# A change to a kernel

A Trainium2 kernel in raw Bass. Each change is traced through the code before it is run; then its result is given, and at the end why.

## The inputs

The reference program's inputs, by name, type and shape:

~~~text
x: float32 [1250, 768]
src: int32 [20000]
dst: int32 [20000]
edge_type_34: int32 [20000]
L0_gnn_W1: float32 [768, 768]
L0_gnn_b1: float32 [768]
L0_gnn_W2: float32 [768, 768]
L0_gnn_b2: float32 [768]
L1_gnn_W_rel: float32 [34, 768, 768]
L1_gnn_W_root: float32 [768, 768]
L1_gnn_b_rgcn: float32 [768]
L1_gnn_W_gcn: float32 [768, 768]
L1_gnn_b_gcn: float32 [768]
L2_gnn_W1: float32 [768, 768]
L2_gnn_att_src1: float32 [768]
L2_gnn_att_dst1: float32 [768]
L2_gnn_b1: float32 [768]
L2_gnn_W2: float32 [768, 768]
L2_gnn_att_src2: float32 [768]
L2_gnn_att_dst2: float32 [768]
L2_gnn_b2: float32 [768]
L3_gnn_W: float32 [768, 768]
L3_gnn_b: float32 [768]
~~~

## The kernel

This version passes the check below. Parts that the changes do not touch are left out, as marked.

~~~python
from contextlib import ExitStack
import concourse.bass as bass
from concourse import mybir
P = 128
F32 = mybir.dt.float32
F32R = mybir.dt.float32r
I32 = mybir.dt.int32
U16 = mybir.dt.uint16
BF16 = mybir.dt.bfloat16
ALU = mybir.AluOpType
ACT = mybir.ActivationFunctionType
AX = mybir.AxisListType
ds = bass.ds
FAR = 1.0e30
EPS = 1.0e-5
SLOPE = 0.2
HIGH_EXACT = 4096
QUAD = 4
class EdgeSems:
    def __init__(self, sem):
        self.pads = sem("pre_pads")
        self.const = sem("pre_const")
# ... lines 23 to 25 left out
        self.floats = sem("pre_floats")
# ... lines 27 to 40 left out
        self.chain = sem("pre_chain")
# ... lines 42 to 54 left out
        self.dinv = sem("adj_dinv")
        self.chain = sem("adj_chain")
class NormSems:
    def __init__(self, sem):
        self.stat = sem("ln0_stat")
        self.root = sem("ln0_root")
        self.norm = sem("ln0_norm")
        self.act = sem("ln0_act")
        self.chain = sem("ln0_chain")
# ... lines 64 to 78 left out
    def __init__(self, sem):
        self.bias = sem("sum_bias")
        self.copied = sem("sum_copied")
        self.turned = sem("sum_turned")
        self.high = sem("sum_high")
        self.low = sem("sum_low")
        self.mm = sem("sum_mm")
        self.yhigh = sem("sum_yhigh")
        self.ylow = sem("sum_ylow")
        self.ymm = sem("sum_ymm")
        self.ofree = sem("sum_ofree")
# ... lines 90 to 98 left out
        self.clip = sem(f"{name}_clip")
        self.exp = sem(f"{name}_exp")
        self.mask = sem(f"{name}_mask")
        self.chain = sem(f"{name}_chain")
        self.kept = sem(f"{name}_kept")
class Transform:
    def __init__(self, sems, first, tiles):
        self.copied, self.turned, self.high, self.low, self.mm, self.ohigh, self.ofree = sems
        self.first, self.last = first, first + tiles
# ... lines 108 to 110 left out
        self.first, self.last = first, first + tiles
# ... lines 112 to 122 left out
def gnn_stack(nc, A, out):
    x, src, dst, rel = A["x"], A["src"], A["dst"], A["edge_type_34"]
    N, D = x.shape
    E = src.shape[0]
    NR = A["L1_gnn_W_rel"].shape[0]
    KB = D // P
    KG = KB // 2
    HF = D // 2
    NT = -(-N // P)
    NP = NT * P
    EC = -(-E // P)
    ECP = -(-(EC + QUAD - 1) // QUAD) * QUAD
    EFULL = E // P
    ELAST = E - EFULL * P
    CH = NR + (E - 1) // P
    CH += CH % 2
    RC = CH + 1
    YROWS = ECP * P + P
    LASTROWS = N - (NT - 1) * P
    assert D % (2 * P) == 0 and NT % 2 == 0 and NR % 2 == 0 and KB == 6 and ELAST > 0
    x_state = nc.dram_tensor("x_state", (NP, D), F32).ap()
    h_table = nc.dram_tensor("h_table", (NP, D), F32).ap()
    records = nc.dram_tensor("records", (P * RC, 2), I32).ap()
    messages = nc.dram_tensor("messages", (YROWS, D), F32).ap()
    inv_table = nc.dram_tensor("inv_table", (NP * NR, 1), F32).ap()
    with ExitStack() as ctx:
        def sb(name, shape, dt):
            return ctx.enter_context(nc.sbuf_tensor(name, shape, dt))
        def sem(name):
            return ctx.enter_context(nc.semaphore(name))
        adj = sb("adj", [P, NT, NP], U16)
        h_act = sb("h_act", [P, NT, D], F32)
        xw = sb("xw", [P, 2, NT, D], F32R)
        w_a = sb("w_a", [P, 2, KB, D], F32R)
        w_raw = sb("w_raw", [P, KB, D], F32)
        agg_w = sb("agg_w", [P, 2, NT, P], F32R)[:]
        h_t = sb("h_t", [P, 2, KB, P], F32R)
        rows = sb("rows", [P, 4, D], F32)
        bias = rows[:, 3, :]
        iota_n = sb("iota_n", [P, NP], U16)
        ident = sb("ident", [P, P], F32)
        ones = sb("ones", [P, P], F32)
        ident_bf = sb("ident_bf", [P, P], BF16)
        ones_r = sb("ones_r", [P, 2], F32R)
        consts = sb("consts", [P, 3], F32)
        node_of = sb("node_of", [P, NT], F32)
        edge = sb("edge", [P, 3, ECP], F32)
        rec_out = sb("rec_out", [P, ECP, 3], I32)
        rec_in = sb("rec_in", [P, RC + 2, 2], I32)
        rec_stage = sb("rec_stage", [P, 4, 3], I32)
# ... lines 173 to 182 left out
        dinv = sb("dinv", [P, NT], F32)
# ... lines 184 to 186 left out
        stats = sb("stats", [P, 2, 6], F32)
        mv = sb("mv", [P, 5], F32)
# ... lines 189 to 191 left out
        n_small = NR + 6
        small = bias[:, 0:8 * n_small].rearrange("p (a n) -> p a n", a=8)
        smalli = bias[:, 8 * n_small:10 * n_small].bitcast(I32).rearrange("p (a n) -> p a n", a=2)
        inv_cnt = bias[:, 10 * n_small:10 * n_small + NT * NR].rearrange("p (t r) -> p t r", t=NT)
        w_b = xw[:].rearrange("p a t d -> p (a t d)")[:, 0:2 * KB * D].rearrange("p (a k d) -> p a k d", a=2, k=KB)
        w_slot = [w_a[:], w_b]
        y_part = xw[:, :, 0:QUAD, :]
        h_flat = h_act[:].rearrange("p t d -> p (t d)")
        rows_flat = rows[:].rearrange("p a d -> p (a d)")
        raw_flat = w_raw[:].rearrange("p k d -> p (k d)")
        n_eq = NR * ECP
        run_count = h_flat[:, 0:n_eq]
        eq_rel = raw_flat[:, 0:n_eq // 2].bitcast(BF16)
# ... lines 205 to 209 left out
        logit = [rows_flat[:, g * (NP // 2):(g + 1) * (NP // 2)].rearrange("p (s d) -> p s d", d=P) for g in range(2)]
# ... lines 211 to 214 left out
        xtile = rows[:, 2, :]
        att_rows = [xtile, bias]
        def x_place(n, u):
            return xtile if n in ("L2a", "L2b") else rows[:, u, :]
        def x_count(n, t, u):
            return t * 8 + (16 - 8 * u + ("", "L0b", "L1", "L3").index(n) * 8 * NT)
        self_hot = rows_flat[:, NP:NP + (NP + NR) // 2].bitcast(BF16)
        diag = rows_flat[:, NP:NP + 2 * P]
        zero_rows = agg_flat[:, 0:3 * D].rearrange("p (r d) -> p r d", d=D)
        stage_a = rows_flat[:, 0:3 * P].bitcast(I32).rearrange("p (a n) -> p a n", a=3)
        stage_b = rows_flat[0:32, 3 * P:6 * P].bitcast(I32).rearrange("p (a n) -> p a n", a=3)
        float_a = rows_flat[:, 6 * P:9 * P].rearrange("p (a n) -> p a n", a=3)
        float_b = rows_flat[0:32, 9 * P:12 * P].rearrange("p (a n) -> p a n", a=3)
# ... lines 228 to 233 left out
        before = h_flat[:, work0 + 3 * ECP:work0 + 3 * ECP + P]
        ps = ctx.enter_context(nc.psum_tensor("ps", [P, 8, 512], F32))
        ps_flat = ps[:].rearrange("p b n -> p (b n)")
        turn_bank = (0, 1, 6)
        def turn_out(k):
            return ps[:, turn_bank[k // 2], (k % 2) * P:(k % 2 + 1) * P]
        def turn_group(g):
            return ps[:, turn_bank[g], 0:2 * P]
        def acc_out(u):
            return ps[:, 2 + 2 * u:4 + 2 * u, 0:HF]
        def halves(ap):
            return ap.rearrange("p (h n) -> p h n", h=2)
        LIST = ["L0a", "L0b"] + ["rel"] * NR + ["root", "L1", "L2a", "L2b", "L3"]
# ... lines 247 to 250 left out
        pre = EdgeSems(sem)
# ... lines 252 to 257 left out
        C = AdjSems(sem)
        LN = NormSems(sem)
        STAGES = ("L0a", "L0b", "L1", "L2a", "L2b", "L3")
        t_sems = [sem(f"t_{n}") for n in ("copied", "turned", "high", "low", "mm", "ohigh", "ofree")]
        g_sems = [sem(f"g_{n}") for n in ("high", "low", "mm", "ofree")]
        RESID = ("L0b", "L1", "L2b", "L3")
        T = {n: Transform(t_sems, i * NT, NT) for i, n in enumerate(STAGES)}
        G = {n: Aggregation(sem, "g" + n, g_sems, i * NT, NT, n in RESID, n != "L3", n in ("L2a", "L2b"))
             for i, n in enumerate(STAGES)}
        S = {n: ScoreSems(sem, "s" + n) for n in ("L2a", "L2b")}
        R = RelSems(sem)
        y_store = [sem(f"y_store{u}") for u in range(2)]
        Q = SumSems(sem)
        y_land = [sem(f"y_land{b}") for b in range(QUAD)]
        block = ctx.enter_context(nc.Block())
        BIAS = {"L0a": "L0_gnn_b1", "L0b": "L0_gnn_b2", "L1": "L1_gnn_b_gcn", "L2a": "L2_gnn_b1", "L2b": "L2_gnn_b2",
                "L3": "L3_gnn_b"}
        DENSE = {"L0a": "L0_gnn_W1", "L0b": "L0_gnn_W2", "root": "L1_gnn_W_root", "L1": "L1_gnn_W_gcn",
                 "L2a": "L2_gnn_W1", "L2b": "L2_gnn_W2", "L3": "L3_gnn_W"}
        QMAX = NT * (ECP // QUAD)
        BH = NT // 2
        def tile_pairs(eng, body):
            with eng.Fori(0, NT // 2 - 1) as i:
                for u in range(2):
                    body(2 * i + u, u, True, True)
            body(NT - 2, 0, True, False)
            body(NT - 1, 1, False, False)
        def bounds(eng, table, at, hi):
            return (eng.value_load(table[0:1, ds(at, 1)], min_val=0, max_val=hi),
                    eng.value_load(table[0:1, ds(at + 1, 1)], min_val=0, max_val=hi))
        def quads(eng, t):
            q0, q1 = bounds(eng, ctl_quad, t, QMAX)
            return q0, q1, eng.value_load(ctl_col[0:1, ds(t, 1)], min_val=0, max_val=EC - 1)
        def column(c0, q, q0, k, last=ECP - 1):
            return nc.s_assert_within(c0 + q * QUAD + k - q0 * QUAD, 0, last,
                                      skip_runtime_bounds_check_because="a tile's quads end within the padded columns")
        def each_tile(eng, body):
            with eng.Fori(0, NT - 1) as t:
                body(t, True)
            body(NT - 1, False)
        def tile_rows(ap, t):
            return ap[:, ds(t, 1), :].rearrange("p a d -> p (a d)")
        def score_row(t, which):
            return ps_flat[:, ds(t % 2 * (6 * 512) + which * 512, P)]
        @block.sync
        def _(sp):
# ... lines 304 to 322 left out
            def half_weights(h, w):
                sp.dma_start(w_raw[:, 3 * h:3 * h + 3, :], w[3 * h * P:3 * (h + 1) * P, :].rearrange("(k p) d -> p k d", p=P))\
                  .then_inc(w_land[h], 16)
            def dense_weights(n, w):
                for h in range(2):
                    sp.wait_ge(w_low, 2 * n - 1 + h)
                    half_weights(h, w)
            def bias_row(name, signal, after, count):
                sp.wait_ge(after, count)
                sp.dma_start(bias, A[name].rearrange("(a d) -> a d", a=1).broadcast_to([P, D])).then_inc(signal, 16)
# ... lines 333 to 406 left out
            for n, last, nxt in (("L2a", "L1", "L2b"), ("L2b", "L2a", "L3")):
                sp.wait_ge(G[last].ofree, G[last].last + 2)
                if n == "L2a":
                    sp.wait_ge(G[last].norm, NT)
                for k, part in enumerate(("src", "dst")):
                    a = A[f"L2_gnn_att_{part}{1 if n == 'L2a' else 2}"]
# ... lines 413 to 423 left out
        def _(pool):
            pool.memset(stage_b, -1).then_inc(pre.pads, 1)
            pool.memset(agg_f, 0.0).then_inc(pre.zeros, 1)
            pool.memset(ident[:], 0.0).then_inc(pre.const, 1)
            pool.memset(before[:], 1.0).then_inc(pre.const, 1)
            pool.memset(ones[:], 1.0).then_inc(pre.const, 1)
            pool.memset(ones_r[:].bitcast(F32), 1.0).then_inc(pre.const, 1)
            pool.memset(consts[:, 0:1], EPS).then_inc(pre.const, 1)
            pool.memset(consts[:, 1:2], FAR).then_inc(pre.const, 1)
            pool.iota(consts[:, 2:3], pattern=[[1, 1]], base=CH, channel_multiplier=RC,
                      allow_small_or_imprecise_dtypes=True).then_inc(pre.const, 1)
            pool.iota(iota_n[:], pattern=[[1, NP]], base=0, channel_multiplier=0,
                      allow_small_or_imprecise_dtypes=True).then_inc(pre.const, 1)
            pool.iota(node_of[:], pattern=[[P, NT]], base=0, channel_multiplier=1,
                      allow_small_or_imprecise_dtypes=True).then_inc(pre.const, 1)
            pool.iota(col_no, pattern=[[1, ECP]], base=0, channel_multiplier=0,
                      allow_small_or_imprecise_dtypes=True).then_inc(pre.const, 1)
            pool.iota(col_up, pattern=[[1, ECP]], base=1, channel_multiplier=0,
                      allow_small_or_imprecise_dtypes=True).then_inc(pre.const, 1)
            pool.iota(col_down, pattern=[[-1, ECP]], base=ECP, channel_multiplier=0,
                      allow_small_or_imprecise_dtypes=True).then_inc(pre.const, 1)
            pool.memset(w_index[:], 0).then_inc(pre.const, 1)
            pool.wait_ge(pre.const, 13)
            pool.affine_select(out=ident[:], in_=ident[:], compare_op=ALU.not_equal, fill=1.0, base=0,
                               pattern=[[-1, P]], channel_multiplier=1).then_inc(pre.const, 1)
            pool.affine_select(out=before[:], in_=before[:], compare_op=ALU.is_gt, fill=0.0, base=0,
                               pattern=[[1, P]], channel_multiplier=-1).then_inc(pre.const, 1)
            pool.memset(rec_in[:, :, 0:1], 0).then_inc(pre.const, 1)
            pool.iota(rec_in[:, :, 1:2], pattern=[[0, RC + 2], [1, 1]], base=ECP * P, channel_multiplier=1).then_inc(pre.const, 1)
            pool.iota(rec_out[:, :, 2:3], pattern=[[P, ECP], [1, 1]], base=0, channel_multiplier=1).then_inc(pre.const, 1)
            pool.wait_ge(pre.const, 18)
            pool.sem_inc(pre.filled, 1)
            pool.wait_ge(pre.recs, 16)
            pool.wait_ge(pre.rec_ready, 1)
            def put(j, k, turn):
                pool.wait_ge(rec_slot[k], 16 * turn)
                pool.sem_inc(turn_taken, 1)
                pool.tensor_copy(rec_stage[:, k, :], rec_out[:, ds(j, 1), :].rearrange("p a w -> p (a w)"))\
                    .then_inc(pre.rec_copy, 1)
                pool.wait_ge(pre.rec_copy, j + 1)
                pool.sem_inc(turn_taken, 1)
                pool.indirect_dma_start(out=records, out_offset=bass.IndirectOffsetOnAxis(rec_stage[:, k, 0:1], 0),
                                        in_=rec_stage[:, k, 1:3], in_offset=None).then_inc(rec_slot[k], 16)
            with pool.Fori(0, (EC - 1) // 4) as i:
                for k in range(4):
# ... lines 469 to 478 left out
            def gather(c, copied):
                pool.tensor_copy(gather_at, rec_in[:, ds(c, 1), 0:1].rearrange("p a w -> p (a w)")).then_inc(R.addr, 1)
                pool.tensor_copy(w_at, w_index[:, ds(c, 1)]).then_inc(R.addr, 1)
                pool.wait_ge(R.addr, copied)
                pool.sem_inc(turn_taken, 1)
                pool.indirect_dma_start(out=rows[:, 1, :], out_offset=None, in_=h_table,
                                        in_offset=bass.IndirectOffsetOnAxis(gather_at, 0)).then_inc(R.got, 16)
                pool.indirect_dma_start(out=w_got, out_offset=None, in_=inv_table,
                                        in_offset=bass.IndirectOffsetOnAxis(w_at, 0)).then_inc(R.wgot, 16)
            def keep(c):
                pool.wait_ge(R.wgot, c * 16 + 16)
                pool.sem_inc(turn_taken, 1)
                pool.tensor_copy(w_edge[:, ds(c, 1)], w_got).then_inc(R.wkept, 1)
                pool.wait_ge(R.wkept, c + 1)
                pool.sem_inc(turn_taken, 1)
                pool.wait_ge(R.copied, c + 1)
                pool.sem_inc(turn_taken, 1)
# ... lines 496 to 519 left out
        def _(act):
            def split_high(n, slot, after, count):
                act.wait_ge(after, count)
                for h in range(2):
                    act.wait_ge(w_land[h], n * 16 + 16)
                    act.activation(w_slot[slot][:, 0, 3 * h:3 * h + 3, :], w_raw[:, 3 * h:3 * h + 3, :], ACT.Copy)\
                       .then_inc(w_high, 1)
            def turn_high(s, t, busy):
                for g in range(KG):
                    act.wait_ge(s.turned, KG * t + (g + 1))
                    if busy:
                        act.wait_ge(s.mm, KG * t + (g + 1 - KG))
                    act.activation(h_t[:, 0, 2 * g:2 * g + 2, :], turn_group(g).rearrange("p (k n) -> p k n", k=2), ACT.Copy)\
                       .then_inc(s.high, 1)
            def transform(n):
                s = T[n]
                turn_high(s, s.first, False)
                def one(t, u, more, _):
                    if more:
                        turn_high(s, t + (s.first + 1), True)
                    act.wait_ge(s.mm, KG * t + KG * (s.first + 1))
                    act.activation(halves(tile_rows(xw[:, 0], t)), acc_out(u), ACT.Copy,
                                   scale=dinv[:, ds(t, 1)] if n not in S else 1.0).then_inc(s.ohigh, 1)
                    if n in S:
                        act.wait_ge(S[n].kept, t + 1)
                        act.wait_ge(S[n].best, 2 * t)
                        for k in range(2):
                            act.activation(pen[:, k, :], adj[:, ds(t, 1), k * (NP // 2):(k + 1) * (NP // 2)]
                                           .rearrange("p a n -> p (a n)"), ACT.Relu,
                                           bias=consts[:, 1:2], scale=-FAR).then_inc(S[n].pen, 1)
                tile_pairs(act, one)
            def root_and_relu(s, t, root):
                if root:
                    act.wait_ge(s.stat, t + 1)
                    act.activation(mv[:, 2:3], mv[:, 1:2], ACT.Sqrt, bias=consts[:, 0:1]).then_inc(s.root, 1)
                act.wait_ge(s.norm, t + 1)
                act.activation(tile_rows(h_act, t), tile_rows(h_act, t), ACT.Relu).then_inc(s.act, 1)
            def agg_gcn(n):
                g = G[n]
                def high(t, busy):
                    for k in range(2):
                        if busy:
                            act.wait_ge(g.mm, 2 * t + (2 * g.first + k - 1))
                        act.activation(agg_w[:, 0, BH * k:BH * (k + 1), :], adj[:, BH * k:BH * (k + 1), ds(t * P, P)], ACT.Copy)\
                           .then_inc(g.high, 1)
                high(0, False)
                def one(t, u, more, _):
                    if more:
                        high(t + 1, True)
                    if n != "L3":
                        root_and_relu(g, t, n in RESID)
                tile_pairs(act, one)
            def agg_gat(n, following):
                g, s = G[n], S[n]
                def weights(t, busy):
                    act.wait_ge(s.row, t + 1)
                    for k in range(2):
                        if busy:
                            act.wait_ge(g.low, 2 * t + (2 * g.first + k - 1))
                        for b in range(BH):
                            ins = act.activation(logit[k][:, b, :], score_row(t, 0), ACT.Identity,
                                                 bias=att_s[:, BH * k + b:BH * k + b + 1])
                        ins.then_inc(s.z, 1)
                    for k in range(2):
                        act.wait_ge(s.clip, 2 * t + (k + 1))
                        act.activation(logit[k], logit[k], ACT.Exp).then_inc(s.exp, 1)
                    for k in range(2):
                        act.wait_ge(s.mask, 2 * t + (k + 1))
                        if busy:
                            act.wait_ge(g.mm, 2 * t + (2 * g.first + k - 1))
                        act.activation(agg_w[:, 0, BH * k:BH * (k + 1), :], logit[k], ACT.Copy).then_inc(g.high, 1)
                act.wait_ge(s.turned, 1)
                weights(0, False)
                split_high(w_no[following], 0, T[n].mm, KG * T[n].last)
                def one(t, u, more, _):
                    if more:
                        weights(t + 1, True)
                    root_and_relu(g, t, n in RESID)
                tile_pairs(act, one)
            act.wait_ge(pre.tile_ctl, 2)
            act.wait_ge(pre.const, 18)
            with act.Fori(0, NT) as t:
                q1 = act.value_load(ctl_quad[0:1, ds(t + 1, 1)], min_val=0, max_val=QMAX)
                act.wait_ge(C.mm, q1 * QUAD + 2)
                act.wait_ge(C.turned, t)
                act.activation(adj_t, ps_flat[:, 0:NP], ACT.Copy, accum_out=deg[:, ds(t, 1)]).then_inc(C.evac, 1)
                act.wait_ge(C.turned, t + 1)
                act.activation(adj[:, :, ds(t * P, P)], ps_flat[:, 3 * 512:3 * 512 + NP].rearrange("p (s d) -> p s d", d=P),
                               ACT.Copy).then_inc(C.copied, 1)
            act.wait_ge(C.evac, NT)
            act.activation(small[:, 7, 0:NT], deg[:], ACT.Sqrt).then_inc(C.root, 1)
# ... lines 611 to 632 left out
            def root_high(t):
                for g in range(KG):
                    act.wait_ge(Q.turned, KG * t + (g + 1))
                    act.wait_ge(Q.mm, KG * t)
                    act.activation(h_t[:, 0, 2 * g:2 * g + 2, :], turn_group(g).rearrange("p (k n) -> p k n", k=2), ACT.Copy)\
                       .then_inc(Q.high, 1)
            def sum_tile(t, more):
                q0, q1, c0 = quads(act, t)
                with act.Fori(q0, q1) as q:
                    for k in range(QUAD):
                        act.wait_ge(y_land[k], q * 16 + 16)
                        act.wait_ge(Q.ymm, q * QUAD + (k + 1))
                        j = column(c0, q, q0, k)
                        act.activation(y_part[:, 0, k, :], w_raw[:, k, :], ACT.Copy,
                                       scale=w_edge[:, ds(j, 1)]).then_inc(Q.yhigh, 1)
                if more:
                    root_high(t + 1)
# ... lines 650 to 662 left out
        def _(dve):
            done = [0]
            def link(ins):
                done[0] += 1
                ins.then_inc(pre.chain, 1)
                dve.wait_ge(pre.chain, done[0])
            def split_low(n, slot):
                for h in range(2):
                    dve.wait_ge(w_high, n * 2 + (h + 1))
                    w = w_slot[slot]
                    dve.tensor_tensor(w[:, 1, 3 * h:3 * h + 3, :], w_raw[:, 3 * h:3 * h + 3, :],
                                      w[:, 0, 3 * h:3 * h + 3, :].bitcast(F32), ALU.subtract).then_inc(w_low, 1)
            def turn_low(s, t):
                for g in range(KG):
                    dve.wait_ge(s.high, KG * t + (g + 1))
                    dve.tensor_tensor(h_t[:, 1, 2 * g:2 * g + 2, :], turn_group(g).rearrange("p (k n) -> p k n", k=2),
                                      h_t[:, 0, 2 * g:2 * g + 2, :].bitcast(F32), ALU.subtract).then_inc(s.low, 1)
            def transform(n):
                s = T[n]
                def copy(t, u):
                    dve.tensor_copy(rows[:, u, :], tile_rows(h_act, t)).then_inc(s.copied, 1)
                copy(0, 0)
                copy(1, 1)
                turn_low(s, s.first)
                if n in S:
                    dve.memset(low_best, 4.0 * FAR).then_inc(S[n].kept, 1)
                    dve.wait_ge(S[n].att_row, 32)
                def one(t, u, more, two):
                    if more:
                        turn_low(s, t + (s.first + 1))
                    if two:
                        dve.wait_ge(s.turned, KG * t + KG * (s.first + 1))
                        copy(t + 2, u)
                    dve.wait_ge(s.ohigh, t + (s.first + 1))
                    ins = dve.scalar_tensor_tensor(
                        halves(tile_rows(xw[:, 1], t)), acc_out(u), 1.0 if n in S else dinv[:, ds(t, 1)],
                        halves(tile_rows(xw[:, 0], t).bitcast(F32)), ALU.mult, ALU.subtract)
                    if n in S:
                        dve.wait_ge(S[n].kept, t + 1)
                        dve.sem_inc(turn_taken, 1)
                        for k in range(2):
                            ins = dve.tensor_tensor_reduce(halves(att_junk[k]), acc_out(u), halves(att_rows[k]),
                                                           1.0, 0.0, ALU.mult, ALU.add, att_two[:, k, :])
                    ins.then_inc(s.ofree, 1)
                    if n in S:
                        dve.wait_ge(s.ofree, t + (s.first + 3))
                        dve.tensor_copy(att[:, :, ds(t, 1)], att_two[:]).then_inc(S[n].kept, 1)
                        dve.wait_ge(S[n].kept, t + 2)
                        dve.wait_ge(S[n].best, 2 * t)
                        for k in range(2):
                            at = slice(k * (NP // 2), (k + 1) * (NP // 2))
                            dve.wait_ge(S[n].pen, 2 * t + (k + 1))
                            dve.scalar_tensor_tensor(low_best[:, at], pen[:, k, :], att_s[:, ds(t, 1)], low_best[:, at],
                                                     ALU.subtract, ALU.min).then_inc(S[n].best, 1)
                if n == STAGES[0]:
                    dve.sem_inc(s.ofree, 2)
                tile_pairs(dve, one)
            def normalize(s, t, xtile, wait_chain):
                dve.bn_stats(stats[:, 0, :], xtile[:, 0:HF])
                dve.bn_stats(stats[:, 1, :], xtile[:, HF:D]).then_inc(s.chain, 1)
                dve.wait_ge(s.chain, wait_chain + 1)
                dve.sem_inc(turn_taken, 1)
                dve.bn_aggr(mv[:, 0:2], stats[:].rearrange("p a b -> p (a b)")).then_inc(s.stat, 1)
                dve.wait_ge(s.root, t + 1)
                dve.reciprocal(mv[:, 3:4], mv[:, 2:3]).then_inc(s.chain, 1)
                dve.wait_ge(s.chain, wait_chain + 2)
                dve.wait_ge(s.stat, t + 1)
                dve.tensor_scalar(tile_rows(h_act, t), xtile, mv[:, 0:1], mv[:, 3:4], ALU.subtract, ALU.mult)\
                   .then_inc(s.norm, 1)
            def finish(n, t, u):
                g = G[n]
                dve.wait_ge(g.mm, 2 * t + 2 * (g.first + 1))
                scale = dinv[:, ds(t, 1)]
                if n in S:
                    dve.reciprocal(mv[:, 4:5], ps[:, 2 + 2 * u, HF:HF + 1]).then_inc(g.chain, 1)
                    dve.wait_ge(g.chain, (3 * t if n in RESID else t) + 1)
                    scale = mv[:, 4:5]
                ins = dve.scalar_tensor_tensor(halves(tile_rows(h_act, t)), acc_out(u), scale, halves(bias),
                                               ALU.mult, ALU.add)
                ins.then_inc(g.ofree, 1)
                if n not in RESID:
                    dve.wait_ge(g.ofree, t + (g.first + 3))
                    dve.sem_inc(g.norm, 1)
                    return
                dve.wait_ge(g.ofree, t + (g.first + 3))
                if n in S:
                    dve.wait_ge(g.xin, t * 16 + 16)
                else:
                    dve.wait_ge(x_land[u], x_count(n, t, u))
                xtile = x_place(n, u)
                dve.tensor_tensor(xtile, xtile, tile_rows(h_act, t), ALU.add).then_inc(g.xadd, 1)
                if n != "L3":
                    dve.wait_ge(g.xadd, t + 1)
                    normalize(g, t, xtile, 3 * t + 1 if n in S else 2 * t)
            def agg_gcn(n):
                g = G[n]
                def low(t):
                    for k in range(2):
                        dve.wait_ge(g.high, 2 * t + (2 * g.first + k + 1))
                        b = slice(BH * k, BH * (k + 1))
                        dve.tensor_tensor(agg_w[:, 1, b, :], adj[:, b, ds(t * P, P)], agg_f[:, 0, b, :], ALU.subtract)\
                           .then_inc(g.low, 1)
                low(0)
                if n == STAGES[0]:
                    dve.sem_inc(g.ofree, 2)
                dve.wait_ge(g.bias, 16)
                def one(t, u, more, _):
                    if more:
                        low(t + 1)
                    finish(n, t, u)
                tile_pairs(dve, one)
            def agg_gat(n, following):
                g, s = G[n], S[n]
                dve.wait_ge(s.turned, 1)
                link(dve.tensor_reduce(seg_max[:, 0, :], ps_flat[:, 0:NP].rearrange("p (t s) -> p t s", s=P), AX.X, ALU.min))
                link(dve.tensor_tensor(seg_max[:, 0, :], att_d, seg_max[:, 0, :], ALU.subtract))
                link(dve.scalar_tensor_tensor(seg_max[:, 1, :], seg_max[:, 0, :], SLOPE, seg_max[:, 0, :], ALU.mult, ALU.max))
                def diagonals(t):
                    dve.tensor_scalar(diag[:, 0:P], ident[:], att_d[:, ds(t, 1)], None, ALU.mult)
                    dve.tensor_scalar(diag[:, P:2 * P], ident[:], seg_max[:, 1, ds(t, 1)], None, ALU.mult).then_inc(s.diag, 1)
                def weights(t):
                    for k in range(2):
                        dve.wait_ge(s.z, 2 * t + (k + 1))
                        dve.scalar_tensor_tensor(logit[k], logit[k], SLOPE, logit[k], ALU.mult, ALU.max).then_inc(s.chain, 1)
                    for k in range(2):
                        dve.wait_ge(s.chain, 4 * t + (k + 1))
                        dve.tensor_tensor(logit[k], logit[k], score_row(t, 1).unsqueeze(1).broadcast_to([P, BH, P]),
                                          ALU.subtract).then_inc(s.chain, 1)
                    for k in range(2):
                        dve.wait_ge(s.chain, 4 * t + (k + 3))
                        dve.tensor_scalar(logit[k], logit[k], 0.0, None, ALU.min).then_inc(s.clip, 1)
                    for k in range(2):
                        dve.wait_ge(s.exp, 2 * t + (k + 1))
                        dve.tensor_tensor(logit[k], logit[k], adj[:, BH * k:BH * (k + 1), ds(t * P, P)], ALU.mult)\
                           .then_inc(s.mask, 1)
                    for k in range(2):
                        dve.wait_ge(g.high, 2 * t + (2 * g.first + k + 1))
                        b = slice(BH * k, BH * (k + 1))
                        dve.tensor_tensor(agg_w[:, 1, b, :], logit[k], agg_f[:, 0, b, :], ALU.subtract).then_inc(g.low, 1)
                diagonals(0)
                weights(0)
                dve.wait_ge(s.row, 1)
                diagonals(1)
                split_low(w_no[following], 0)
                dve.wait_ge(g.bias, 16)
                def one(t, u, more, two):
                    if more:
                        weights(t + 1)
                    if two:
                        dve.wait_ge(s.row, t + 2)
                        diagonals(t + 2)
                    finish(n, t, u)
                tile_pairs(dve, one)
            dve.wait_ge(pre.const, 18)
            dve.tensor_copy(ident_bf[:], ident[:]).then_inc(pre.floats, 1)
            dve.wait_ge(pre.rows, 48)
            dve.tensor_copy(float_a, stage_a).then_inc(pre.floats, 1)
            dve.wait_ge(pre.rows2, 96)
            dve.tensor_copy(float_b, stage_b).then_inc(pre.floats, 1)
            dve.wait_ge(pre.turned, 1)
            dve.tensor_copy(edge[:, :, 0:P], ps[:, 0, 0:3 * P].rearrange("p (a n) -> p a n", a=3))
# ... lines 824 to 834 left out
            dve.wait_ge(pre.extremes_turned, 1)
            dve.tensor_reduce(small[0:2 * NT, 1, 0:1], ps[0:2 * NT, 2, 0:P], AX.X, ALU.max).then_inc(pre.best, 1)
            dve.wait_ge(pre.row, 1)
            up, down = ps[0:1, 3, 0:NT], ps[0:1, 3, NT:2 * NT]
# ... lines 839 to 929 left out
            def first_norm(t, u, more, _):
                dve.wait_ge(x_land[u], x_count("", t, u))
                normalize(LN, t, rows[:, 1 + u, :], 2 * t)
# ... lines 933 to 941 left out
            def copy_rows(c):
                dve.wait_ge(R.turned, KG * c)
                dve.wait_ge(R.got, 16 * c + 16)
                dve.tensor_copy(rows[:, 0, :], rows[:, 1, :]).then_inc(R.copied, 1)
# ... lines 946 to 965 left out
            def sum_tile(t, more):
# ... lines 967 to 970 left out
                with dve.Fori(q0, q1) as q:
                    for k in range(QUAD):
                        j = column(c0, q, q0, k)
                        dve.wait_ge(Q.ymm, q * QUAD + (k + 1))
                        dve.tensor_scalar(agg_w[:, 0, k, :], iota_n[:, ds(t * P, P)], edge[:, 1, ds(j, 1)], None, ALU.is_equal)
                        dve.wait_ge(Q.yhigh, q * QUAD + (k + 1))
                        dve.scalar_tensor_tensor(y_part[:, 1, k, :], w_raw[:, k, :], w_edge[:, ds(j, 1)],
                                                 y_part[:, 0, k, :].bitcast(F32), ALU.mult, ALU.subtract).then_inc(Q.ylow, 1)
                if more:
                    turn_low(Q, t + 1)
                dve.wait_ge(Q.ymm, q1 * QUAD + QUAD)
                dve.tensor_tensor(halves(tile_rows(h_act, t)), ps[:, ds(t % 2 * 2 + 2, 2), 0:HF], halves(bias), ALU.add)\
                   .then_inc(Q.ofree, 1)
            each_tile(dve, sum_tile)
            dve.wait_ge(Q.ofree, NT + 2)
            split_low(w_no["L1"], 0)
            transform("L1")
            split_low(w_no["L2a"], 0)
            agg_gcn("L1")
            dve.wait_ge(G["L1"].act, NT)
            dve.wait_ge(G["L1"].xout, 16 * NT)
            transform("L2a")
            agg_gat("L2a", "L2b")
            dve.wait_ge(G["L2a"].act, NT)
            transform("L2b")
            agg_gat("L2b", "L3")
            dve.wait_ge(G["L2b"].act, NT)
            transform("L3")
            agg_gcn("L3")
        @block.tensor
        def _(pe):
            def turn(s, tile):
                for g in range(KG):
                    for k in (2 * g, 2 * g + 1):
                        ins = pe.transpose(turn_out(k), tile[:, k * P:(k + 1) * P], ident[:])
                    ins.then_inc(s.turned, 1)
            def products(s, t, g, w, acc, stop):
                pe.wait_ge(s.low, KG * t + (g + 1))
                for k in (2 * g, 2 * g + 1):
                    for a, b in ((0, 0), (0, 1), (1, 0)):
                        for h in range(2):
                            ins = pe.matmul(acc(h), h_t[:, a, k, :], w[:, b, k, h * HF:(h + 1) * HF],
                                            start=(k == 0 and a == 0 and b == 0),
                                            stop=(stop and k == KB - 1 and a == 1), skip_group_check=True)
                ins.then_inc(s.mm, 1)
            def transform(n):
                s = T[n]
                pe.wait_ge(w_low, 2 * (w_no[n] + 1))
                pe.wait_ge(s.copied, s.first + 1)
                turn(s, rows[:, 0, :])
                def one(t, u, more, _):
                    for g in range(KG):
                        if g == 0:
                            pe.wait_ge(s.ofree, t + (s.first + 1))
                        products(s, t + s.first, g, w_a, lambda h: ps[:, 2 + 2 * u + h, 0:HF], True)
                        if g == 0 and more:
                            pe.wait_ge(s.copied, t + (s.first + 2))
                            pe.wait_ge(s.low, KG * t + KG * (s.first + 1))
                            turn(s, rows[:, 1 - u, :])
                tile_pairs(pe, one)
            def aggregate(n):
# ... lines 1032 to 1036 left out
                def rows_of_scores(t):
                    pe.wait_ge(S[n].diag, t + 1)
                    for which in range(2):
                        ins = pe.matmul(score_row(t, which), ones[:], diag[:, which * P:(which + 1) * P], start=True, stop=True)
                    ins.then_inc(S[n].row, 1)
# ... lines 1042 to 1048 left out
                def one(t, u, more, _):
                    if gat and more:
                        rows_of_scores(t + 1)
                    for k in range(2):
                        pe.wait_ge(g.low, 2 * t + (2 * g.first + k + 1))
                        if k == 0:
                            pe.wait_ge(g.ofree, t + (g.first + 1))
                        def block_products(b, parts):
                            for a, c in parts:
                                first, last = b == 0 and a == 0 and c == 0, b == NT - 1 and (gat and a == 1 or not gat and c == 1)
                                for h in range(2):
                                    ins = pe.matmul(ps[:, 2 + 2 * u + h, 0:HF], agg_w[:, a, b, :],
                                                    xw[:, c, b, h * HF:(h + 1) * HF], start=first, stop=last,
                                                    skip_group_check=True)
                                if gat and c == 0:
                                    ins = pe.matmul(ps[:, 2 + 2 * u, HF:HF + 2], agg_w[:, a, b, :], ones_r[:],
                                                    start=False, stop=last, skip_group_check=True)
                            return ins
                        blocks = range(BH * k, BH * (k + 1))
                        if gat:
                            for b in blocks:
                                ins = block_products(b, ((0, 0), (0, 1), (1, 0)))
                        else:
                            block_products(blocks[0], ((0, 0), (0, 1)))
                            with pe.If(low_parts > 0):
                                for b in blocks:
                                    block_products(b, ((1, 0),))
                            for b in blocks[1:]:
                                ins = block_products(b, ((0, 0), (0, 1)))
                        ins.then_inc(g.mm, 1)
                tile_pairs(pe, one)
            pe.wait_ge(pre.const, 18)
            pe.wait_ge(pre.floats, 3)
            for a in range(3):
                pe.transpose(ps[:, 0, a * P:(a + 1) * P], float_a[:, a, :], ident[:])
                ins = pe.transpose(ps[:, 1, a * 32:(a + 1) * 32], float_b[:, a, :], ident[0:32, 0:32])
            ins.then_inc(pre.turned, 1)
            pe.wait_ge(pre.extremes, 1)
            pe.transpose(ps[0:2 * NT, 2, 0:P], small[:, 0, 0:2 * NT], ident[:]).then_inc(pre.extremes_turned, 1)
            pe.wait_ge(pre.best, 1)
            pe.matmul(ps[0:1, 3, 0:2 * NT], small[0:2 * NT, 1, 0:1], ident[0:2 * NT, 0:2 * NT], start=True, stop=True)\
# ... lines 1090 to 1092 left out
            pe.matmul(ps[:, 4, 0:NR], before[:], own, start=True, stop=True, skip_group_check=True)
            pe.matmul(ps[:, 4, 64:64 + NR], ones[:], own, start=True, stop=True, skip_group_check=True).then_inc(pre.prefix, 1)
            cuts = [(0, 512), (512, 1024), (1024, NP + NR)]
            pe.wait_ge(pre.rec_ready, 1)
            pe.sem_inc(C.mm, 2)
            with pe.Fori(0, NT) as t:
                pe.wait_ge(C.self_hot, t + 1)
                pe.wait_ge(C.evac, t)
                pe.wait_ge(C.inv, t)
                for lo, hi in cuts:
                    pe.matmul(ps_flat[:, lo:hi], ident_bf[:], self_hot[:, lo:hi], start=True, stop=False, skip_group_check=True)
                pe.sem_inc(turn_taken, 1)
                q0, q1 = bounds(pe, ctl_quad, t, QMAX)
                with pe.Fori(q0, q1) as q:
                    for k in range(QUAD):
                        pe.wait_ge(C.hot, q * QUAD + (k + 1))
                        for lo, hi in cuts:
                            ins = pe.matmul(ps_flat[:, lo:hi], oh[:, k % 2, 0:P], oh[:, k % 2, P + lo:P + hi],
# ... lines 1111 to 1118 left out
            pe.wait_ge(C.deg_max, 1)
            pe.transpose(ps[0:1, 7, 0:P], small[:, 6, 0:1], ident[:]).then_inc(C.deg_turned, 1)
            transform("L0a")
            aggregate("L0a")
            transform("L0b")
            aggregate("L0b")
            def rel_acc(c):
                return lambda h: ps[:, ds(c % 2 * 2 + (2 + h), 1), 0:HF]
# ... lines 1127 to 1176 left out
def kernel(**inputs):
# ... lines 1178 to 1182 left out
    for name, value in inputs.items():
        a = np.ascontiguousarray(value)
        arrays[f"in_{name}"] = a
        args[name] = nc.dram_tensor(f"in_{name}", a.shape, mybir.dt.from_np(a.dtype), kind="ExternalInput").ap()
    shape = inputs["x"].shape
    out = nc.dram_tensor("out_0", shape, F32, kind="ExternalOutput").ap()
# ... lines 1189 to 1192 left out
~~~

## The check

Each version is built for the chip and then run in the instruction-level simulator with its race detector on. The run must end, and the outputs must be finite and agree with the reference within bounds. A version can fail by a data race, a semaphore race, a deadlock, NaN or inf, wrong values, a read of memory that it has not written, or a refusal by the build. The simulator fills memory that was never written with NaN and refuses most reads of bytes that still belong to an earlier tile. The race detector takes semaphore waits and drains, with what follows from them, as order. Queue order serves between TensorE's matmuls and transposes, except in the row-tile case below; on another engine it does not order a compute instruction's write after an earlier compute instruction's read, whatever the distance. It also counts as data races, when nothing orders them, two engines on one PSUM bank and 32-partition quadrant, reads included; two matmuls from different row tiles of one tiling mode into one bank and quadrant; and two Pool instructions in which different Q7 cores both read or both write the same 16 partitions, the cores being counted from each operand's start partition. A wait on an engine's compute instruction covers its earlier compute instructions. Most reads of SBUF or PSUM bytes last written under another tensor's name are refused, padding included.

## Change 1, to the kernel above

~~~diff
--- before.py
+++ after.py
@@ -152,7 +152,7 @@
             return ctx.enter_context(nc.semaphore(name))
         adj = sb("adj", [P, NT, NP], U16)
         h_act = sb("h_act", [P, NT, D], F32)
-        xw = sb("xw", [P, 2, NT, D], F32R)
+        xw = sb("xw", [P, 2, NT, D + 2], F32R)
         w_a = sb("w_a", [P, 2, KB, D], F32R)
         w_raw = sb("w_raw", [P, KB, D], F32)
         agg_w = sb("agg_w", [P, 2, NT, P], F32R)[:]
@@ -162,8 +162,6 @@
         iota_n = sb("iota_n", [P, NP], U16)
         ident = sb("ident", [P, P], F32)
         ones = sb("ones", [P, P], F32)
-        ident_bf = sb("ident_bf", [P, P], BF16)
-        ones_r = sb("ones_r", [P, 2], F32R)
         consts = sb("consts", [P, 3], F32)
         node_of = sb("node_of", [P, NT], F32)
         edge = sb("edge", [P, 3, ECP], F32)
@@ -195,7 +193,7 @@
         inv_cnt = bias[:, 10 * n_small:10 * n_small + NT * NR].rearrange("p (t r) -> p t r", t=NT)
         w_b = xw[:].rearrange("p a t d -> p (a t d)")[:, 0:2 * KB * D].rearrange("p (a k d) -> p a k d", a=2, k=KB)
         w_slot = [w_a[:], w_b]
-        y_part = xw[:, :, 0:QUAD, :]
+        y_part = xw[:, :, 0:QUAD, 0:D]
         h_flat = h_act[:].rearrange("p t d -> p (t d)")
         rows_flat = rows[:].rearrange("p a d -> p (a d)")
         raw_flat = w_raw[:].rearrange("p k d -> p (k d)")
@@ -218,6 +216,7 @@
             return xtile if n in ("L2a", "L2b") else rows[:, u, :]
         def x_count(n, t, u):
             return t * 8 + (16 - 8 * u + ("", "L0b", "L1", "L3").index(n) * 8 * NT)
+        ident_bf = rows_flat[:, NP + 660:NP + 660 + P // 2].bitcast(BF16)
         self_hot = rows_flat[:, NP:NP + (NP + NR) // 2].bitcast(BF16)
         diag = rows_flat[:, NP:NP + 2 * P]
         zero_rows = agg_flat[:, 0:3 * D].rearrange("p (r d) -> p r d", d=D)
@@ -427,7 +426,6 @@
             pool.memset(ident[:], 0.0).then_inc(pre.const, 1)
             pool.memset(before[:], 1.0).then_inc(pre.const, 1)
             pool.memset(ones[:], 1.0).then_inc(pre.const, 1)
-            pool.memset(ones_r[:].bitcast(F32), 1.0).then_inc(pre.const, 1)
             pool.memset(consts[:, 0:1], EPS).then_inc(pre.const, 1)
             pool.memset(consts[:, 1:2], FAR).then_inc(pre.const, 1)
             pool.iota(consts[:, 2:3], pattern=[[1, 1]], base=CH, channel_multiplier=RC,
@@ -443,7 +441,7 @@
             pool.iota(col_down, pattern=[[-1, ECP]], base=ECP, channel_multiplier=0,
                       allow_small_or_imprecise_dtypes=True).then_inc(pre.const, 1)
             pool.memset(w_index[:], 0).then_inc(pre.const, 1)
-            pool.wait_ge(pre.const, 13)
+            pool.wait_ge(pre.const, 12)
             pool.affine_select(out=ident[:], in_=ident[:], compare_op=ALU.not_equal, fill=1.0, base=0,
                                pattern=[[-1, P]], channel_multiplier=1).then_inc(pre.const, 1)
             pool.affine_select(out=before[:], in_=before[:], compare_op=ALU.is_gt, fill=0.0, base=0,
@@ -451,7 +449,7 @@
             pool.memset(rec_in[:, :, 0:1], 0).then_inc(pre.const, 1)
             pool.iota(rec_in[:, :, 1:2], pattern=[[0, RC + 2], [1, 1]], base=ECP * P, channel_multiplier=1).then_inc(pre.const, 1)
             pool.iota(rec_out[:, :, 2:3], pattern=[[P, ECP], [1, 1]], base=0, channel_multiplier=1).then_inc(pre.const, 1)
-            pool.wait_ge(pre.const, 18)
+            pool.wait_ge(pre.const, 17)
             pool.sem_inc(pre.filled, 1)
             pool.wait_ge(pre.recs, 16)
             pool.wait_ge(pre.rec_ready, 1)
@@ -538,7 +536,7 @@
                     if more:
                         turn_high(s, t + (s.first + 1), True)
                     act.wait_ge(s.mm, KG * t + KG * (s.first + 1))
-                    act.activation(halves(tile_rows(xw[:, 0], t)), acc_out(u), ACT.Copy,
+                    act.activation(halves(tile_rows(xw[:, 0, :, 0:D], t)), acc_out(u), ACT.Copy,
                                    scale=dinv[:, ds(t, 1)] if n not in S else 1.0).then_inc(s.ohigh, 1)
                     if n in S:
                         act.wait_ge(S[n].kept, t + 1)
@@ -597,7 +595,7 @@
                     root_and_relu(g, t, n in RESID)
                 tile_pairs(act, one)
             act.wait_ge(pre.tile_ctl, 2)
-            act.wait_ge(pre.const, 18)
+            act.wait_ge(pre.const, 17)
             with act.Fori(0, NT) as t:
                 q1 = act.value_load(ctl_quad[0:1, ds(t + 1, 1)], min_val=0, max_val=QMAX)
                 act.wait_ge(C.mm, q1 * QUAD + 2)
@@ -695,8 +693,8 @@
                         copy(t + 2, u)
                     dve.wait_ge(s.ohigh, t + (s.first + 1))
                     ins = dve.scalar_tensor_tensor(
-                        halves(tile_rows(xw[:, 1], t)), acc_out(u), 1.0 if n in S else dinv[:, ds(t, 1)],
-                        halves(tile_rows(xw[:, 0], t).bitcast(F32)), ALU.mult, ALU.subtract)
+                        halves(tile_rows(xw[:, 1, :, 0:D], t)), acc_out(u), 1.0 if n in S else dinv[:, ds(t, 1)],
+                        halves(tile_rows(xw[:, 0, :, 0:D], t).bitcast(F32)), ALU.mult, ALU.subtract)
                     if n in S:
                         dve.wait_ge(S[n].kept, t + 1)
                         dve.sem_inc(turn_taken, 1)
@@ -734,7 +732,7 @@
                 dve.wait_ge(g.mm, 2 * t + 2 * (g.first + 1))
                 scale = dinv[:, ds(t, 1)]
                 if n in S:
-                    dve.reciprocal(mv[:, 4:5], ps[:, 2 + 2 * u, HF:HF + 1]).then_inc(g.chain, 1)
+                    dve.reciprocal(mv[:, 4:5], ps[:, 3 + 2 * u, HF:HF + 1]).then_inc(g.chain, 1)
                     dve.wait_ge(g.chain, (3 * t if n in RESID else t) + 1)
                     scale = mv[:, 4:5]
                 ins = dve.scalar_tensor_tensor(halves(tile_rows(h_act, t)), acc_out(u), scale, halves(bias),
@@ -785,15 +783,13 @@
                         dve.wait_ge(s.z, 2 * t + (k + 1))
                         dve.scalar_tensor_tensor(logit[k], logit[k], SLOPE, logit[k], ALU.mult, ALU.max).then_inc(s.chain, 1)
                     for k in range(2):
-                        dve.wait_ge(s.chain, 4 * t + (k + 1))
+                        dve.wait_ge(s.chain, 2 * t + (k + 1))
                         dve.tensor_tensor(logit[k], logit[k], score_row(t, 1).unsqueeze(1).broadcast_to([P, BH, P]),
-                                          ALU.subtract).then_inc(s.chain, 1)
-                    for k in range(2):
-                        dve.wait_ge(s.chain, 4 * t + (k + 3))
-                        dve.tensor_scalar(logit[k], logit[k], 0.0, None, ALU.min).then_inc(s.clip, 1)
+                                          ALU.subtract).then_inc(s.clip, 1)
                     for k in range(2):
                         dve.wait_ge(s.exp, 2 * t + (k + 1))
-                        dve.tensor_tensor(logit[k], logit[k], adj[:, BH * k:BH * (k + 1), ds(t * P, P)], ALU.mult)\
+                        dve.scalar_tensor_tensor(logit[k], logit[k], 1.0, adj[:, BH * k:BH * (k + 1), ds(t * P, P)],
+                                                 ALU.min, ALU.mult)\
                            .then_inc(s.mask, 1)
                     for k in range(2):
                         dve.wait_ge(g.high, 2 * t + (2 * g.first + k + 1))
@@ -813,8 +809,8 @@
                         diagonals(t + 2)
                     finish(n, t, u)
                 tile_pairs(dve, one)
-            dve.wait_ge(pre.const, 18)
-            dve.tensor_copy(ident_bf[:], ident[:]).then_inc(pre.floats, 1)
+            dve.wait_ge(pre.const, 17)
+            dve.tensor_copy(ident_bf, ident[:]).then_inc(pre.floats, 1)
             dve.wait_ge(pre.rows, 48)
             dve.tensor_copy(float_a, stage_a).then_inc(pre.floats, 1)
             dve.wait_ge(pre.rows2, 96)
@@ -989,6 +985,8 @@
             agg_gcn("L1")
             dve.wait_ge(G["L1"].act, NT)
             dve.wait_ge(G["L1"].xout, 16 * NT)
+            dve.memset(xw[:, 0, :, D:D + 2].bitcast(F32), 1.0)
+            dve.memset(xw[:, 1, :, D:D + 2].bitcast(F32), 0.0)
             transform("L2a")
             agg_gat("L2a", "L2b")
             dve.wait_ge(G["L2a"].act, NT)
@@ -1057,12 +1055,10 @@
                             for a, c in parts:
                                 first, last = b == 0 and a == 0 and c == 0, b == NT - 1 and (gat and a == 1 or not gat and c == 1)
                                 for h in range(2):
-                                    ins = pe.matmul(ps[:, 2 + 2 * u + h, 0:HF], agg_w[:, a, b, :],
-                                                    xw[:, c, b, h * HF:(h + 1) * HF], start=first, stop=last,
+                                    wide = HF + (2 if gat and h == 1 else 0)
+                                    ins = pe.matmul(ps[:, 2 + 2 * u + h, 0:wide], agg_w[:, a, b, :],
+                                                    xw[:, c, b, h * HF:h * HF + wide], start=first, stop=last,
                                                     skip_group_check=True)
-                                if gat and c == 0:
-                                    ins = pe.matmul(ps[:, 2 + 2 * u, HF:HF + 2], agg_w[:, a, b, :], ones_r[:],
-                                                    start=False, stop=last, skip_group_check=True)
                             return ins
                         blocks = range(BH * k, BH * (k + 1))
                         if gat:
@@ -1077,7 +1073,7 @@
                                 ins = block_products(b, ((0, 0), (0, 1)))
                         ins.then_inc(g.mm, 1)
                 tile_pairs(pe, one)
-            pe.wait_ge(pre.const, 18)
+            pe.wait_ge(pre.const, 17)
             pe.wait_ge(pre.floats, 3)
             for a in range(3):
                 pe.transpose(ps[:, 0, a * P:(a + 1) * P], float_a[:, a, :], ident[:])
@@ -1100,7 +1096,7 @@
                 pe.wait_ge(C.evac, t)
                 pe.wait_ge(C.inv, t)
                 for lo, hi in cuts:
-                    pe.matmul(ps_flat[:, lo:hi], ident_bf[:], self_hot[:, lo:hi], start=True, stop=False, skip_group_check=True)
+                    pe.matmul(ps_flat[:, lo:hi], ident_bf, self_hot[:, lo:hi], start=True, stop=False, skip_group_check=True)
                 pe.sem_inc(turn_taken, 1)
                 q0, q1 = bounds(pe, ctl_quad, t, QMAX)
                 with pe.Fori(q0, q1) as q:
~~~

### Trace

1. The diff in order.
 - `xw` rows widen from D to D + 2. `ident_bf` and `ones_r` stop being tensors.
 - `y_part` is cut to `0:D`. `ident_bf` becomes a BF16 view of `rows_flat` at NP+660, 64 floats wide.
 - The `ones_r` memset goes, so `pre.const` thresholds drop 13→12 and 18→17 (Pool, ACT, DVE, PE).
 - ACT and DVE writes of `xw` in `transform` take `0:D`.
 - `finish` reads its denominator from bank 3+2u instead of 2+2u.
 - GAT `weights`: the clip pass goes, `s.chain` goes from 4 to 2 per tile, subtract now signals `s.clip`, and masking becomes min 1 then multiply.
 - Two DVE memsets fill `xw` columns D and D+1 before `transform("L2a")`.
 - The aggregate matmul for h=1 is HF+2 wide and the separate ones matmul is gone. `ident_bf[:]` becomes `ident_bf`.

2. Shapes. KB is 6, so D=768 and HF=384. `w_b` needs 9216 elements out of 1540·NT, so NT≥6. The offset 660 fits NT=10, NP=1280. Twelve tiles would put `adj`, `h_act`, `xw`, `w_a`, `w_raw` and `agg_w` alone at 36864+36864+73728+36864+18432+12288=215040 bytes, above 208 KiB, so NT is at most 10. Space: `xw` grows 2·10·2·4=160 bytes per partition, while 256 and 8 bytes are freed. The total shrinks.

3. `pre.const` counts. Before the first Pool wait: ident, before, ones, EPS, FAR, CH iota, iota_n, node_of, col_no, col_up, col_down, w_index: 12. Two selects, one memset and two iotas follow: 17. Every printed wait matches. Waits in the left-out sync lines cannot be checked.

4. Does anything overwrite the new `ident_bf`? With NP=1280 it lies at 1940..2004 of `rows_flat`. `stage_a` is 0..384, `stage_b` 384..768, `float_a` 768..1152, `float_b` 1152..1536. `self_hot` is 1280..1280+(1280+NR)/2, which ends at or below 1940 for NR≤40. `bias`, holding `small` and `inv_cnt`, starts at 2304. All of these are disjoint from `ident_bf`. The x loads for `first_norm` land in rows 1 and 2, covering 768..2304. `self_hot` already reaches into row 2 (1536 upward) and is read by the very matmul that reads `ident_bf`, so a load ordered after the last `self_hot` read is ordered after this one too. The load's own wait is in left-out lines, as are DVE lines 839 to 929.

5. Who writes it before the first read? DVE `dve.tensor_copy(ident_bf, ident[:]).then_inc(pre.floats, 1)`; PE has `pe.wait_ge(pre.floats, 3)` earlier in its stream. The name is `rows` for write and read. For BF16, 128 elements are exactly 64 floats. Closed.

6. The views of wider `xw`. `tile_rows(xw[:, 0, :, 0:D], t)` merges a size-1 dimension of stride 770 with 768 columns. Can that be merged? `adj[:, ds(t, 1), k * (NP // 2):...]` merges a size-1 dimension whose stride NP differs from its inner length in the same way, so the form is accepted. `w_b` flattens the full tensor, still contiguous: 9216 of 15400. `y_part` now spans 0..3078 and 7700..10778 in flat elements, against 0..3072 and 7680..10752. In `w_b` the second still starts in a=1, k=4. The first gains six columns of a=0, k=4, in weight half 1, which the old span already entered at k=3. No new half is touched.

7. Memsets. `xw[:, 0, :, D:D + 2]` gets 1.0 and `xw[:, 1, :, D:D + 2]` gets 0.0, through an F32 bitcast as `ones_r` was filled. Are earlier readers finished? Part of those bytes were once in `w_b`, read by PE in the relation phase. DVE has since run `agg_gcn("L1")`, whose last `finish` waits for `g.mm` at 2·9+2·(first+1), and PE completes matmuls in program order by the Trainium skill's TensorE page. Is the first PE read ordered after them? They carry no increment, but later DVE instructions such as the `s.copied` copies and `g.low` do, and PE waits `g.low` before each aggregate half. A wait on an engine's compute instruction covers its earlier compute instructions. No DVE neighbour reads these columns. Do they survive to L2b? Printed writers after this use `0:D` and weights go to slot 0, `w_a`. Where `att_junk` and `pen` live is left out.

8. Wide matmul. h=0 writes 384 columns from 0..384; h=1 writes 386 columns from 384..770, inside the row and inside a 512-column bank. At b=0, a=0, c=0 the start flag covers all 386 columns of bank 3+2u. The two extra columns accumulate: (0,0) adds high·1, (0,1) adds high·0, (1,0) adds low·1. That equals the former sum, which ran for c=0 in both a. For u=0 the bank is 3, for u=1 it is 5, and the reciprocal reads `ps[:, 3 + 2 * u, HF:HF + 1]`, matching. The non-GAT path keeps wide=384 and never reads the extra columns before their memset.

9. Is the denominator read ordered? `dve.wait_ge(g.mm, ...)` stands before it, and `g.ofree` follows on a later DVE instruction, so PE cannot restart that bank pair first. PSUM rule: two groups open at once in one bank and quadrant cannot both use start; h=0 and h=1 use different banks. Closed.

10. `s.chain` and `s.clip`. t=0: two leaky-relu increments give 1, 2; the subtract waits are 1 and 2. t=1: counts 3, 4; waits 3, 4. t=9: 19, 20; waits 19, 20. No printed line other than these uses `s.chain`; `link` uses `pre.chain` and `finish` uses `g.chain`. `s.clip` rises two per tile from the subtract, and ACT waits 2t+k+1 before `Exp`. The subtract's read of logit follows the leaky-relu completion. `Exp` follows the subtract, and the mask follows `s.exp`.

11. Score-row reuse. PE rewrites score rows for t+2 after `s.diag`, signalled by `diagonals(t + 2)`, which DVE issues after `weights(t + 1)`. The subtract of tile t is earlier on DVE, hence covered. The removed clip touched only SBUF.

12. Values. For a neighbour, logit minus the maximum is at most rounding above 0, so min(exp, 1) agrees with exp(min(z, 0)). For a non-neighbour, exp may be large; min gives 1, and the adjacency count 0 gives 0. Could exp be inf? It needs an excess above about 88. A destination with no neighbour would have a bound near -2e29 and would do so, but `ident_bf` times `self_hot` is built per tile to add self loops, and an empty row would already have had denominator 0. For ordinary inputs the excess likely stays below 88, though input scale is not printed. In the arithmetic even inf would become 1 before the multiply, so no NaN arises in the product, but the check can fail a version for the inf itself.

13. Operand legality of `scalar_tensor_tensor(logit, logit, 1.0, adj..., ALU.min, ALU.mult)`: both are SBUF with all partitions from 0, 3-D shape [P, BH, P], U16 second input as in the former `tensor_tensor`. The argument order matches the leaky-relu line. Legal.

14. Weighing. No printed line fails. The riskiest access is PE's read of `xw` columns D and D+1, closed by the memsets preceding `transform("L2a")` and by PE's wait on `g.low`. Next is `ident_bf` inside `rows`, closed by disjoint offsets and `pre.floats`. What remains is exp overflow and unseen users of row 2 or `pre.const`. The forecast is a pass.

Verdict before the run: it passes the check (chance of passing: 82 in 100).

### Result

The version passed the check. It also gave the right result on a Trainium2 chip.

## Why change 1 passed

A near version was refused by the build:

~~~text
AssertionError: ran out of SBUF while allocating tensor stats (dt.float32[128, 2, 6]); need 48B, have 48B (base=229296, top=229344)
  line 1185, in kernel: gnn_stack(nc, args, out)
  line 186, in gnn_stack: stats = sb("stats", [P, 2, 6], F32)
  line 150, in sb: return ctx.enter_context(nc.sbuf_tensor(name, shape, dt))
~~~

From that version to this one:

~~~diff
--- before.py
+++ after.py
@@ -163,5 +163,4 @@
         ident = sb("ident", [P, P], F32)
         ones = sb("ones", [P, P], F32)
-        ident_bf = sb("ident_bf", [P, P], BF16)
         consts = sb("consts", [P, 3], F32)
         node_of = sb("node_of", [P, NT], F32)
@@ -218,4 +217,5 @@
         def x_count(n, t, u):
             return t * 8 + (16 - 8 * u + ("", "L0b", "L1", "L3").index(n) * 8 * NT)
+        ident_bf = rows_flat[:, NP + 660:NP + 660 + P // 2].bitcast(BF16)
         self_hot = rows_flat[:, NP:NP + (NP + NR) // 2].bitcast(BF16)
         diag = rows_flat[:, NP:NP + 2 * P]
@@ -811,5 +811,5 @@
                 tile_pairs(dve, one)
             dve.wait_ge(pre.const, 17)
-            dve.tensor_copy(ident_bf[:], ident[:]).then_inc(pre.floats, 1)
+            dve.tensor_copy(ident_bf, ident[:]).then_inc(pre.floats, 1)
             dve.wait_ge(pre.rows, 48)
             dve.tensor_copy(float_a, stage_a).then_inc(pre.floats, 1)
@@ -1097,5 +1097,5 @@
                 pe.wait_ge(C.inv, t)
                 for lo, hi in cuts:
-                    pe.matmul(ps_flat[:, lo:hi], ident_bf[:], self_hot[:, lo:hi], start=True, stop=False, skip_group_check=True)
+                    pe.matmul(ps_flat[:, lo:hi], ident_bf, self_hot[:, lo:hi], start=True, stop=False, skip_group_check=True)
                 pe.sem_inc(turn_taken, 1)
                 q0, q1 = bounds(pe, ctl_quad, t, QMAX)
~~~

The tightest place is SBUF space. `xw = sb("xw", [P, 2, NT, D + 2], F32R)` adds 16·NT bytes per partition, 160 if NT is 10, while dropping `ones_r` returns 8 by shape. Dropping the `ident_bf` tensor returns 256 more, so the total falls.

The near version widened `xw` but kept `ident_bf = sb("ident_bf", [P, P], BF16)`. It was refused at `stats`: "need 48B, have 48B (base=229296, top=229344)". The gap is exactly 48, yet the request was refused. The limit comes from the message.

The line that keeps this version right is `ident_bf = rows_flat[:, NP + 660:NP + 660 + P // 2].bitcast(BF16)`, 64 floats inside `rows`. It starts past the end of `self_hot` while NR is at most 1320 − NP (40 at NP=1280), past `float_b`, and ends before `bias`. DVE writes it under `pre.floats`, and PE waits for 3 before reading.

The wide product also holds. Its 386 columns fit a 512-column bank, the added columns are 1.0 in part 0 and 0.0 in part 1, and `finish` reads column HF of bank 3 + 2u.

The trace in hindsight. The forecast was right. Step 2 decided the space question with 160 bytes added against 256 and 8 freed, and steps 4 and 5 closed the new view.

Step 2's "above 208 KiB, so NT is at most 10" stands. Adding `h_t` (6144) and `rows` (12288) gives 233472, above even top=229344. The Trainium skill's SBUF page gives about 208 KiB usable.

Step 10 is too broad in "No printed line other than these uses `s.chain`": `normalize` also increments and waits on `s.chain`, but its `s` is `LN` or `g`, so the counts in step 10 stand.

Step 14 did not rank space among the risks, though the near version broke there. Steps 4, 7 and 12 leaned on left-out lines (later use of row 2, the place of `att_junk` and `pen`, the content of `self_hot`). The pass settles those doubts, and exp overflow, for the tested inputs.

To carry over. When a change widens an SBUF tensor in a nearly full kernel, set the added bytes against the freed ones, and do not count on filling the gap exactly. When a constant is moved into a view of a shared buffer to pay for it, check its offsets and lifetime against the buffer's other views.
